# Graph network layers with DFT convolution, message passing and gated update

A Trainium2 kernel in raw Bass, and a series of changes to it. Each change is traced through the code, then its result is given.

The first stage runs the NB batches through TURNS = NB + 11 turns: in turn i each engine runs its first_* function, and a block under `live(i, lag)` handles batch i - lag. Engines are ordered only by named semaphores through `Engine.wait_ge`, which leaves out a wait already covered by an earlier one on that engine; many fp32 products use high and low F32R parts in `mm3`. The second stage reloads the stored spectra into xl and multiplies them bin by bin, with its p2 buffers laid over the p1 buffers of the first stage; `first_stage_done`, `last_spectra_stored` and the waits of `load_first_spectra` separate the two. The staging buffers for weights (st_w0 to s2m) share bytes with ms, ax, nm, uvh and uv in the same way. The third stage takes pairs of batches through inverse transforms in PSUM banks 4 to 7, branch sums, gate products in banks 0 to 3, and output stores.

## The inputs

The reference program's inputs, by name, type and shape:

~~~text
x: float32 [64, 256, 256]
adj: float32 [64, 256, 256]
L0_gnn_W: float32 [256, 256]
L0_gnn_b: float32 [256]
L1_gnn_w_se: float32 [3, 256]
L1_gnn_b_se: float32 [3]
L1_gnn_conv1_w: float32 [256, 256, 1]
L1_gnn_bn1_g: float32 [256]
L1_gnn_bn1_b: float32 [256]
L1_gnn_bn1_m: float32 [256]
L1_gnn_bn1_v: float32 [256]
L1_gnn_conv2_w: float32 [256, 256, 17]
L1_gnn_bn2_g: float32 [256]
L1_gnn_bn2_b: float32 [256]
L1_gnn_bn2_m: float32 [256]
L1_gnn_bn2_v: float32 [256]
L1_gnn_w_msg: float32 [256, 256]
L1_gnn_b_msg: float32 [256]
L1_gnn_w_ih: float32 [768, 512]
L1_gnn_b_ih: float32 [768]
L1_gnn_w_hh: float32 [768, 256]
L1_gnn_b_hh: float32 [768]
~~~

## The kernel

This version passes the check below. Parts that the changes do not touch are left out, as marked.

~~~python
import math
from contextlib import ExitStack
import numpy as np
import concourse.bass as bass
from concourse import mybir
F32 = mybir.dt.float32
F32R = mybir.dt.float32r
ACT = mybir.ActivationFunctionType
ALU = mybir.AluOpType
AX_X = mybir.AxisListType.X
NT = 80
NF = NT // 2
TILE = 64
EPS = 1e-5
TINY = 1e-30
def bins():
    return [(0, False), (NF, False)] + [(f, im) for f in range(1, NF) for im in (False, True)]
def spectrum_rows(s, inverse=False):
    out = []
    for f, im in bins():
        v = -np.sin(2 * np.pi * f * s / NT) if im else np.cos(2 * np.pi * f * s / NT)
        out.append(v * ((1.0 if f in (0, NF) else 2.0) / NT) if inverse else v)
# ... lines 23 to 28 left out
REACHED = ((0, 72), (0, 136), (56, 200), (120, 256), (184, 256))
GT_COLUMNS = sum(end - first for first, end in REACHED)
# ... lines 31 to 46 left out
class Place:
    def __init__(self, nc, at):
        self.nc, self.at = nc, at
    def __call__(self, name, shape, dt=F32):
        t = self.nc.alloc_sbuf_tensor_at(name, shape, dt, offset=self.at)
        self.at += -(-4 * math.prod(shape[1:]) // 32) * 32
        return t
    def hl(self, name, shape):
        return [self(f"{name}{h}", shape, F32R) for h in "hl"]
class Engine:
    def __init__(self, e):
        self.e, self.past = e, {}
    def wait_ge(self, sem, v):
        if v > self.past.get(sem.name, 0):
            self.past[sem.name] = v
            self.e.wait_ge(sem, v)
def mm3(lhs, rhs, o, first, last, pairs):
    n = 3 * len(pairs)
    i = 0
    for l, r in pairs:
        for a, c in ((0, 0), (0, 1), (1, 0)):
            yield lhs[a][l], rhs[c][r], o, first and i == 0, last and i == n - 1
            i += 1
def multiply(e, steps):
    for l, r, o, start, stop in steps:
        done = e.matmul(o, l, r, start=start, stop=stop, skip_group_check=True)
    return done
NAMES = """
half one ident_in col_in eye2_in w0_in b0_in tt_in w1_in se_in bm_in ft_in gt_in tap0 tap1 s2t
consts crs diag rows normrow w1s chi clo ones taps
ldx0 ldx1 lda0 lda1 lat0 lat1 st0 ag0a ag0 deg0 degm rs0 dd sd sbias hd ah agg aghi aglo
out0 u x2 sx20 sx21 st1 ag1a ag1 rs1 n1b xn xnt xt sxt xxhi xxlo s uvf uvh uv cm0 cm1 tcm0 tcm1 h1 mshi mslo
dist af am axhi axlo nmp nm snm dft0 dft1 xe0 xe1 sxa0 sxa1 sxb0 sxb1
unit wev wevd lxh0 lxh1 xsum xhi xlo wsum wpart whi0 whi wlo frq com mt ye sy0 sy1 sy2 sy3
lwg0 lwg1 lwg2 lwg3 lwg4 lwg5 wghi wg ly0 ly1 ly2 ly3 lxn0 lxn1 lnm0 lnm1 nmhi nmlov nmlop xnhi xnlov xnlop
idf xct xchi xclo ghn gr gin gz gn tr v w nn tz dl e oo lx20 lx21 ot osb so0 so1
""".split()
def gnn_kernel(nc, x, adj, adjt, w0t, w1mt, wset, wgt, w2r, bc, cols, ftab, gtab, ttab, eye, out):
    NB = x.shape[0]
    NP, NG = NB // 2, NB // 4
    NW = -(-256 // 7)
    UNITS = 2 * -(-NW // 3)
# ... lines 89 to 93 left out
    x2_d = nc.dram_tensor("x2_d", (NB, 256, 256), F32, kind="Internal").ap()
    xh_d = nc.dram_tensor("xh_d", (128, 2, NF // 2, NG, 64), F32, kind="Internal").ap()
    xn_d = nc.dram_tensor("xn_d", (NP, 128, 2, 2, 256), F32, kind="Internal").ap()
    x2_v = x2_d.rearrange(blocked, n=2, i=32, h=2, k=32)
    y_d = nc.dram_tensor("y_d", (NB, 4 * NT, 256), F32, kind="Internal").ap()
    nm_d = nc.dram_tensor("nm_d", (NB, 128, 512), F32, kind="Internal").ap()
    with ExitStack() as ctx:
        S = {n: ctx.enter_context(nc.semaphore(n)) for n in NAMES}
        P = [ctx.enter_context(nc.psum_tensor(f"P{i}", [128, 512], F32)) for i in range(8)]
# ... lines 103 to 116 left out
        xnf = [third(f"xnf{i}", [128, 2, 2, 256]) for i in range(2)]
        nms = [third(f"nms{i}", [128, 2, 256]) for i in range(2)]
        xnx = [third.hl("xnx0", [128, 2, 512])]
        p1, p2, p3 = Place(nc, keep.at), Place(nc, keep.at), Place(nc, keep.at)
        ft = p1("ft", [128, 2 * NT])
        hd = [p1(f"hd{i}", [128, 2, 256]) for i in range(2)]
        ah = [p1(f"ah{i}", [128, 512]) for i in range(2)]
        w0 = p1.hl("w0", [128, 2, 256])
        w1m = p1.hl("w1m", [128, 2, 512])
        wse = p1.hl("wse", [128, 2, 128])
        b0 = p1("b0", [128, 256])
        b1m = p1("b1m", [128, 512])
        half = p1("half", [128, 4])
        guard = p1("guard", [128, 4])
        s2t = p1("s2t", [119, NW])
        sm = [p1(f"sm{i}", [128, 64]) for i in range(7)]
        ag = p1.hl("ag", [128, 512])
        xn = p1("xn", [128, 2, 256])
        xt = p1("xt", [128, 512])
        xx = p1.hl("xx", [128, 512])
        p1.at = spectra_at = keep.at + 40960
        xs = [p1(f"x{i}", [128, 2, 256]) for i in range(5)]
        a_ = [p1(f"a{i}", [128, 2, 256]) for i in range(2)]
        eye2 = p1("eye2", [128, 512])
        at = [p1(f"at{i}", [128, 512]) for i in range(7)]
        x2 = [p1(f"x2{i}", [128, 2, 256]) for i in range(2)]
        uvf = p1("uvf", [128, 2, 256])
        stage = Place(nc, p1.at)
        st_w0 = stage("st_w0", [128, 2, 256])
        st_w1 = stage("st_w1", [128, 2, 512])
        st_se = stage("st_se", [128, 2, 128])
        ones = stage("ones", [128, 128])
        diag = stage("diag", [128, 6, 128])
        s1r = stage("s1r", [128, 256])
        s2r = stage("s2r", [128, 7 * NW])
        s2m = stage("s2m", [119, NW, 7])
        ms = p1.hl("ms", [128, 2, 256])
        ax = p1.hl("ax", [128, 512])
        nm = p1("nm", [128, 512])
        uvh = p1("uvh", [128, 2, 256], F32R)
        uv = p1("uv", [128, 2, 256], F32R)
        tcm = p1("tcm", [128, 2, 512])
        h1 = [p1(f"h1{i}", [128, 2, 256]) for i in range(2)]
        af = p1("af", [128, 512])
        xst = [p1(f"xst{i}", [128, 2, NT, 16]) for i in range(2)]
        wf.append(p2("wf1", [128, 20, 2, 256]))
        assert p2.at == spectra_at
        xl = [p2(f"xl{i}", [128, 32, 64]) for i in range(2)]
        xh = [p2.hl(f"xh{i}", [128, 2, 2, 256]) for i in range(3)]
        wh = [p2.hl(f"wh{i}", [128, 2, 2, 256]) for i in range(3)]
        xsum = [p2(f"xsum{i}", [128, 2, 256]) for i in range(3)]
        wsum = [p2(f"wsum{i}", [128, 2, 256]) for i in range(3)]
        mt = [p2(f"mt{i}", [128, 256]) for i in range(2)]
        yo = [p2(f"yo{i}", [128, 512]) for i in range(4)]
        xnx.append(p3.hl("xnx1", [128, 2, 512]))
        yt = [p3(f"yt{i}", [128, 5, 128]) for i in range(4)]
        nmx = [p3.hl(f"nmx{i}", [128, 2, 512]) for i in range(2)]
        xct = [p3(f"xct{i}", [128, 2, 256]) for i in range(2)]
        xcx = [p3.hl(f"xcx{i}", [128, 2, 2, 256]) for i in range(2)]
# ... lines 176 to 183 left out
        TURNS = NB + 11
        def loaded(b, ring):
            return 16 * (b // ring + 1)
        def parts(b):
            return min(7, 256 - 7 * b)
        def live(i, lag, n=NB):
            return 0 <= i - lag < n
        def load_x(e, b):
            e.wait_ge(S["st0"], b - 1)
            e.wait_ge(S["x2"], b - 4)
            e.e.dma_start(xs[b % 5][:, :, :], x_v[b]).then_inc(S[f"ldx{b % 2}"], 16)
        def load_adj(e, b):
            e.wait_ge(S["deg0"], b - 1)
            e.e.dma_start(a_[b % 2][:, :, :], adj_v[b]).then_inc(S[f"lda{b % 2}"], 16)
        def load_adjt(e, b):
            e.wait_ge(S["ah"], b - 1)
            e.wait_ge(S["am"], b - 6)
            e.e.dma_start(at[b % 7][:, :].rearrange("p (t m) -> p t m", t=2), adjt_v[b]).then_inc(
                S[f"lat{b % 2}"], 16)
        def store_spectra(e, k):
# ... lines 204 to 208 left out
        def first_sync(e, i):
# ... lines 210 to 232 left out
            if live(i, 8, NW):
                j = i - 8
                n = 17 * parts(j)
                e.wait_ge(S["taps"], j - 1)
                e.e.dma_start(taps[0:n, j, :], w2r[119 * j:119 * j + n]).then_inc(S[f"tap{j % 2}"], 16)
        def spectrum_out(e, b, c):
            g, j = b // 4, b % 4
# ... lines 240 to 245 left out
        def relu(e, b):
# ... lines 247 to 249 left out
            e.e.activation(h1[b % 2][:, :, :], tcm[:, :, 0:256], ACT.Relu).then_inc(S["h1"], 1)
        def first_scalar(e, i):
            if live(i, 5):
                b = i - 5
# ... lines 254 to 256 left out
                e.wait_ge(S["s"], b)
                e.e.copy(xx[0][:, :], xt[:, :]).then_inc(S["xxhi"], 1)
            if live(i, 6):
                b = i - 6
# ... lines 261 to 333 left out
        def agg_low(e, b):
            e.wait_ge(S["aghi"], b + 1)
            e.wait_ge(S["out0"], b)
            e.e.tensor_tensor(ag[1][:, :], P[AG][:, :], ag[0][:, :], ALU.subtract).then_inc(S["aglo"], 1)
# ... lines 338 to 447 left out
        def moments(e, m, base, done):
            mv = m[:, base + 12:base + 16].rearrange("p (t s) -> p s t", t=2)
            e.e.tensor_tensor(m[:, base + 16:base + 18], guard[:, 0:2], mv[:, 0, :], ALU.subtract)
            e.e.tensor_tensor(m[:, base + 18:base + 20], guard[:, 2:4], mv[:, 1, :], ALU.add).then_inc(done, 1)
        def first_gpsimd(e, i):
            if live(i, 4):
                b = i - 4
                m = sm[b % 7]
                e.wait_ge(S["ag1"], b + 1)
                moments(e, m, 40, S["ag1a"])
                e.wait_ge(S["ag1a"], b + 1)
                e.e.tensor_tensor(m[:, 36:38], m[:, 58:60], half[:, 0:2], ALU.pow).then_inc(S["rs1"], 1)
                e.wait_ge(S["rs1"], b + 1)
                e.e.tensor_tensor(m[:, 38:40], m[:, 56:58], m[:, 36:38], ALU.mult).then_inc(S["n1b"], 1)
            if live(i, 1):
                b = i - 1
                m = sm[b % 7]
                e.wait_ge(S["ag0"], b + 1)
                moments(e, m, 0, S["ag0a"])
                e.wait_ge(S["ag0a"], b + 1)
                e.wait_ge(S["degm"], b + 1)
                e.e.tensor_tensor(m[:, 26:30], m[:, 18:22], half[:, 0:4], ALU.pow).then_inc(S["rs0"], 1)
                e.wait_ge(S["rs0"], b + 1)
                e.e.tensor_tensor(m[:, 30:32], m[:, 28:30], m[:, 24:26], ALU.mult).then_inc(S["dd"], 1)
                e.wait_ge(S["dd"], b + 1)
                e.e.tensor_tensor(m[:, 32:34], m[:, 26:28], m[:, 30:32], ALU.mult).then_inc(S["sd"], 1)
                e.wait_ge(S["sd"], b + 1)
                e.e.tensor_tensor(m[:, 34:36], m[:, 16:18], m[:, 32:34], ALU.mult).then_inc(S["sbias"], 1)
            if live(i, 10, NW):
                j = i - 10
                e.wait_ge(S[f"tap{j % 2}"], loaded(j, 2))
                e.wait_ge(S["s2t"], 2)
                n = 17 * parts(j)
                e.e.tensor_scalar(taps[0:n, j, :], taps[0:n, j, :], s2t[0:n, j:j + 1], None,
                                  ALU.mult).then_inc(S["taps"], 1)
            if live(i, 6):
                b = i - 6
                e.wait_ge(S["af"], b + 1)
                e.wait_ge(S[f"lat{b % 2}"], loaded(b, 2))
                e.e.tensor_tensor(af[:, :], af[:, :], at[b % 7][:, :], ALU.mult).then_inc(S["am"], 1)
                e.wait_ge(S["axhi"], b + 1)
                e.wait_ge(S["nmp"], b)
                e.e.tensor_tensor(ax[1][:, :], af[:, :], ax[0][:, :], ALU.subtract).then_inc(S["axlo"], 1)
        def first_tensor(e, i):
            if live(i, 3):
# ... lines 493 to 496 left out
                e.wait_ge(S["xe1"], b - 4)
                e.wait_ge(S["clo"], 1)
                for n in range(2):
                    t = multiply(e.e, mm3([{f: h[:, f * 256 + n * 128:f * 256 + n * 128 + 128] for f in range(2)}
# ... lines 501 to 532 left out
                e.wait_ge(S["af"], b)
                for m in range(2):
                    t = e.e.matmul(P[DIST][:, m * 256:m * 256 + 256], uv[0:96, 0, m * 128:m * 128 + 128],
                                   uv[0:96, 1, :], start=True, stop=True, skip_group_check=True)
                t.then_inc(S["dist"], 1)
            if live(i, 5):
                b = i - 5
                e.wait_ge(S["xxhi"], b + 1)
                e.wait_ge(S["xxlo"], b + 1)
                e.wait_ge(S["clo"], 3)
                multiply(e.e, mm3([{c: h[:, c, :] for c in range(2)} for h in wse],
                                  [{c: h[:, c * 256:c * 256 + 256] for c in range(2)} for h in xx],
                                  P[SXN][:, 0:256], True, True, [(0, 0), (1, 1)])).then_inc(S["s"], 1)
            if live(i, 7):
                b = i - 7
                e.wait_ge(S["h1"], b + 1)
                e.wait_ge(S["ft_in"], 16)
                for c, k in ((0, DFT), (1, OUT0)):
                    if c == 1:
                        e.wait_ge(S["u"], min(b + 5, NB))
                    e.wait_ge(S[f"xe{c}"], b)
                    for n in range(2):
                        t = e.e.matmul(P[k][:, n * 2 * NT:n * 2 * NT + 2 * NT], h1[b % 2][:, n, c * 128:c * 128 + 128],
                                       ft[:, :], start=True, stop=True, skip_group_check=True)
                    t.then_inc(S[f"dft{c}"], 1)
            if live(i, 5):
                b = i - 5
                for k, n, name, freed in ((CM1, 1, "cm1", "tcm1"), (CM0, 0, "cm0", "tcm0")):
                    e.wait_ge(S[freed], b)
                    multiply(e.e, mm3([{c: h[:, c * 256 + n * 128:c * 256 + n * 128 + 128] for c in range(2)}
                                       for h in xx],
                                      [{c: h[:, c, :] for c in range(2)} for h in w1m],
                                      P[k][:, :], True, True, [(0, 0), (1, 1)])).then_inc(S[name], 1)
            if live(i, 4):
                b = i - 4
                e.wait_ge(S["xn"], b + 1)
                e.wait_ge(S["ident_in"], 16)
# ... lines 570 to 582 left out
        ONE_BANK, EARLY = 6, 10
        UNITS_INSIDE = {NB + 3: (1,), NB + 4: (3,), NB + 5: (5,)}
        UNITS_BEHIND = {NB + 2: (0,), NB + 3: (2,), NB + 4: (4,), NB + 5: (6, 7, 8, 9)}
        def unit_bank(n):
            return AG if n < ONE_BANK else 4 + n % 4
        def units_out(e, n):
            e.wait_ge(S["wevd"], min(n, EARLY))
            e.wait_ge(S["wev"], n - EARLY)
        def filter_unit(e, n):
            part = n // UNITS
            c, j0, turns = unit_parts(n)
            k = unit_bank(n)
            e.wait_ge(S["taps"], NW)
            e.wait_ge(S["tt_in"], 16)
            if n < ONE_BANK:
                e.wait_ge(S["aglo"], NB)
                e.wait_ge(S["wevd"], n)
            else:
                for name in ("aglo", "uvf", "xxlo", "tcm0", "tcm1"):
                    e.wait_ge(S[name], NB)
                units_out(e, max(n - 3, ONE_BANK))
            for m in range(turns):
# ... lines 605 to 625 left out
        AHEAD = 4
        def units_in(f, chunk):
# ... lines 628 to 633 left out
            return range(first + n * m // 18, first + n * (m + 1) // 18)
        def load_groups(e, q, first, end):
            for c in range(2):
                e.e.dma_start(xl[q % 2][:, 16 * c + first:16 * c + end, :],
                              xh_d[:, c, q, first:end, :]).then_inc(
                                  S[f"lxh{q % 2}"], 16)
        def load_first_spectra(e):
            for name in ("x2", "hd", "deg0", "ah"):
                e.wait_ge(S[name], NB)
            e.wait_ge(S["sxa0"], 32 * (NG // 2))
            e.wait_ge(S["sxa1"], 32 * (NG // 2 - 1))
# ... lines 645 to 656 left out
        def spectra_loaded(e, f):
            e.wait_ge(S[f"lxh{f // 2 % 2}"], 32 * (f // 4 + 2))
        def bin_of(f):
            return xl[f // 2 % 2][:, :, 32 * (f % 2):32 * (f % 2) + 32].rearrange("p g (q t) -> p q g t", q=2)
        def by_group(t):
            return t[:, :, :, :].rearrange("p q c (g t) -> p q (c g) t", g=16)
# ... lines 663 to 677 left out
        def weights_of(f):
            return wf[f // 10 % 2][:, 2 * (f % 10):2 * (f % 10) + 2, :, :]
        IN_PSUM = 31
        def first_part(f):
            return P[6 + f % 2][:, :].rearrange("p (c o) -> p c o", c=2)
# ... lines 683 to 703 left out
        def weights_lo(e, f):
            h, l = wh[f % 3]
            if f == 0:
                e.wait_ge(S["whi0"], 1)
                e.e.tensor_tensor(l[:, 0, :, :], weights_of(0)[:, 0, :, :], h[:, 0, :, :], ALU.subtract)
                e.wait_ge(S["whi"], 1)
                e.e.tensor_tensor(l[:, 1, :, :], weights_of(0)[:, 1, :, :], h[:, 1, :, :],
                                  ALU.subtract).then_inc(S["wlo"], 1)
                return
            e.wait_ge(S["whi"], f + 1)
            e.wait_ge(S["frq"], 2 * f - 4)
            if f < IN_PSUM:
                e.e.tensor_tensor(l[:, :, :, :], weights_of(f), h[:, :, :, :], ALU.subtract).then_inc(S["wlo"], 1)
                return
            e.wait_ge(S["wpart"], f + 1 - IN_PSUM)
            e.e.tensor_tensor(l[:, 0, :, :], first_part(f), h[:, 0, :, :], ALU.subtract)
            e.e.tensor_tensor(l[:, 1, :, :], weights_of(f)[:, 1, :, :], h[:, 1, :, :], ALU.subtract).then_inc(S["wlo"], 1)
        def main(chunk):
            return P[chunk]
        def common(chunk):
            return P[2 + chunk]
        def freq(e, f, chunk):
# ... lines 726 to 744 left out
            product(main(chunk)[:, 0:256], 1 if f else 0, 0)
            product(main(chunk)[:, 256:512], 0 if f else 1, 1).then_inc(S["frq"], 1)
        def common_out(e, f, chunk):
            n = 2 * f + chunk
# ... lines 749 to 768 left out
        def load_wg(e, c):
            e.wait_ge(S["whi"], 30)
            e.wait_ge(S["wlo"], 30)
            e.e.dma_start(raw_wg[c][:, :], wgt.rearrange("(k p) n -> k p n", p=128)[c]).then_inc(S[f"lwg{c}"], 16)
        def load_y(e, b):
            e.wait_ge(S["frq"], 2 * NF)
            e.wait_ge(S["idf"], b - 3)
            for n in (b // 32, b // 32 + 2):
                e.wait_ge(S[f"sy{n}"], 16 * (2 * NF // 4))
            for o in range(2):
                e.e.dma_start(yt[b % 4][64 * o:64 * o + 64, :, :], y_d[b].rearrange("(q p) o -> p q o", p=64)[
                    :, :, 128 * o:128 * o + 128]).then_inc(S[f"ly{b % 4}"], 16)
        def load_pair(e, p):
            e.wait_ge(S["whi"], 30)
            e.wait_ge(S["wlo"], 30)
            e.wait_ge(S["dl"], 2 * (p - 1))
            e.e.dma_start(xnf[p % 2][:, :, :, :], xn_d[p]).then_inc(S[f"lxn{p % 2}"], 16)
        def load_nm(e, b):
            e.wait_ge(S["whi"], 30)
            e.wait_ge(S["wlo"], 30)
            e.wait_ge(S["nmlov"], min(b - 1, 2))
            e.wait_ge(S["nmlop"], b - 3)
            e.e.dma_start(nms[b % 2][:, :, :].rearrange("p c t -> p (c t)"), nm_d[b]).then_inc(S[f"lnm{b % 2}"], 16)
        def out_tile(p, o, q):
            return x2l[p % 2][32 * q:32 * q + 32, o, :, :].rearrange("p n (j k) -> p n j k", k=32)
        def load_x2(e, p):
            e.wait_ge(S["frq"], 2 * NF)
            e.wait_ge(S[f"so{p % 2}"], 128 * (p // 2))
            for o in range(2):
                for q in range(4):
                    e.e.dma_start(out_tile(p, o, q), x2_v[p, o, q]).then_inc(S[f"lx2{p % 2}"], 16)
        def store_out_half(e, i, quarters):
            e.wait_ge(S["osb"], 2 * NP + i)
            for q in quarters:
                e.e.dma_start(out_v[NP - 1, 1, q][:, i], out_tile(NP - 1, 1, q)[:, i]).then_inc(
                    S[f"so{(NP - 1) % 2}"], 16)
        def store_out(e, p, o, quarters):
            e.wait_ge(S["osb"], 2 * p + o + 1)
            for q in quarters:
                e.e.dma_start(out_v[p, o, q], out_tile(p, o, q)).then_inc(S[f"so{p % 2}"], 16)
        WG = (4, 5, 2, 3, 0, 1)
# ... lines 810 to 814 left out
        def split_wg_lo(e, k):
            c = WG[k]
            e.wait_ge(S["wghi"], k + 1)
            e.wait_ge(S["unit"], 4 * UNITS)
            e.e.tensor_tensor(wg[1][:, c, :], raw_wg[c][:, :], wg[0][:, c, :], ALU.subtract).then_inc(S["wg"], 1)
        def split_nm_hi(e, b):
            p, n = b // 2, b % 2
# ... lines 822 to 824 left out
        def split_nm_lo(e, b, done):
# ... lines 826 to 828 left out
            e.wait_ge(S["gz"], 2 * (p - 1))
            e.e.tensor_tensor(o[1], nms[b % 2][:, :, :], o[0], ALU.subtract).then_inc(done, 1)
        def split_xn_hi(e, p):
            e.wait_ge(S[f"lxn{p % 2}"], loaded(p, 2))
            e.wait_ge(S["gz"], 2 * (p - 1))
            e.e.copy(xnx[p % 2][0][:, :, :],
                     xnf[p % 2][:, :, :, :].rearrange("p c i t -> p c (i t)")).then_inc(S["xnhi"], 1)
        def split_xn_lo(e, p, done):
            o = xnx[p % 2]
            e.wait_ge(S["xnhi"], p + 1)
            e.wait_ge(S["gz"], 2 * (p - 1))
            e.e.tensor_tensor(o[1][:, :, :], xnf[p % 2][:, :, :, :].rearrange("p c i t -> p c (i t)"),
                              o[0][:, :, :], ALU.subtract).then_inc(done, 1)
        def idft_bank(b, o):
            return 4 + 2 * (b % 2) + o
        def idft_columns(b):
            return 256 * (b // 2 % 2)
        def idft(e, b):
            e.wait_ge(S[f"ly{b % 4}"], 2 * loaded(b, 4))
            e.wait_ge(S["gt_in"], 16)
            e.wait_ge(S["xct"], b // 4 * 4)
            y = yt[b % 4]
            at = idft_columns(b)
            g = 0
            for q, (first, end) in enumerate(REACHED):
                for o in range(2):
                    rows = slice(64 * o, 64 * o + 64)
                    t = e.e.matmul(P[idft_bank(b, o)][:, at + first:at + end], y[rows, q, :], gt[rows, g:g + end - first],
                                   start=q == 0, stop=q == 4, skip_group_check=True)
                g += end - first
            t.then_inc(S["idf"], 1)
        def branch_sum(e, b):
            p, n = b // 2, b % 2
            t = xct[b % 2]
            e.wait_ge(S["idf"], (b // 4 + 1) * 4)
            at = idft_columns(b)
            e.wait_ge(S[f"lxn{p % 2}"], loaded(p, 2))
            e.wait_ge(S["xclo"], b - 1)
            e.wait_ge(S["xchi"], b - 1)
            for c in range(2):
                d = e.e.scalar_tensor_tensor(out=t[:, c, :], in0=P[idft_bank(b, c)][:, at:at + 256],
                                             scalar=b2[:, c:c + 1], in1=xnf[p % 2][:, c, n, :],
                                             op0=ALU.add, op1=ALU.add)
            d.then_inc(S["xct"], 1)
        def branch_lo(e, b):
            p, n = b // 2, b % 2
            t, o = xct[b % 2], xcx[p % 2]
            e.wait_ge(S["xchi"], b + 1)
            e.wait_ge(S["gz"], 2 * (p - 1))
            e.e.scalar_tensor_tensor(out=o[1][:, :, n, :], in0=t[:, :, :], scalar=0.0, in1=o[0][:, :, n, :],
                                     op0=ALU.max, op1=ALU.subtract).then_inc(S["xclo"], 1)
        def branch_vector(e, b):
            branch_sum(e, b)
            branch_lo(e, b)
        def branch_scalar(e, b):
            p, n = b // 2, b % 2
            e.wait_ge(S["xct"], b + 1)
            e.wait_ge(S["gz"], 2 * (p - 1))
            e.e.activation(xcx[p % 2][0][:, :, n, :], xct[b % 2][:, :, :], ACT.Relu).then_inc(S["xchi"], 1)
        HN, R, IN, Z = 0, 1, 2, 3
        LAST_Z = (Z, HN)
        def gate(e, p, o, k, n, blocks, first, last, at=0, end=512):
            xc = [h[:, :, :, :].rearrange("p c i t -> p c (i t)") for h in xcx[p % 2]]
            mov = [{**{c: xc[h][:, c, at:end] for c in range(2)},
# ... lines 893 to 895 left out
            return multiply(e.e, mm3(w, mov, P[k][:, 0:end - at], first, last, [(c, c) for c in blocks]))
        def gates_tensor(e, p, o, middle):
            n = 2 * p + o
            e.wait_ge(S["xnhi"], p + 1)
            e.wait_ge(S["xnlov"], 1)
            e.wait_ge(S["xnlop"], p)
            e.wait_ge(S["wg"], 2)
            e.wait_ge(S["ye"], 2 * NF - 1)
            e.wait_ge(S["gn"], n)
            if n != 1:
                gate(e, p, o, HN, 2, [4, 5], True, True).then_inc(S["ghn"], 1)
            e.wait_ge(S["ye"], 2 * NF)
            e.wait_ge(S["tr"], n)
            gate(e, p, o, R, 0, [4, 5], True, False)
            if n == 0:
                gate(e, p, o, Z, 1, [4, 5], True, False)
            e.wait_ge(S["wg"], 4)
            e.wait_ge(S["nmhi"], 2 * p + 2)
            e.wait_ge(S["nmlov"], 2)
            e.wait_ge(S["nmlop"], 2 * p)
            gate(e, p, o, R, 0, [2, 3], False, False)
            if n == 0:
                gate(e, p, o, Z, 1, [2, 3], False, False)
                middle()
                gate(e, p, o, IN, 2, [2, 3], True, False)
                e.wait_ge(S["gn"], 1)
                gate(e, p, 1, HN, 2, [4, 5], True, True).then_inc(S["ghn"], 1)
            e.wait_ge(S["wg"], 6)
            e.wait_ge(S["xchi"], 2 * p + 2)
            e.wait_ge(S["xclo"], 2 * p + 2)
            gate(e, p, o, R, 0, [0, 1], False, True).then_inc(S["gr"], 1)
            if n == 0:
                gate(e, p, o, IN, 2, [0, 1], False, True).then_inc(S["gin"], 1)
                gate(e, p, o, Z, 1, [0, 1], False, True).then_inc(S["gz"], 1)
                return
            e.wait_ge(S["w"], n)
            gate(e, p, o, IN, 2, [2, 3, 0, 1], True, True).then_inc(S["gin"], 1)
            e.wait_ge(S["tz"], n)
            if n == 2 * NP - 1:
                e.wait_ge(S["gn"], 2 * NP)
                for i, k in enumerate(LAST_Z):
                    gate(e, p, o, k, 1, [4, 5, 2, 3, 0, 1], True, True, 256 * i, 256 * i + 256).then_inc(S["gz"], 1)
                return
            gate(e, p, o, Z, 1, [4, 5, 2, 3, 0, 1], True, True).then_inc(S["gz"], 1)
# ... lines 940 to 962 left out
        def gates_vector(e, p, o, late):
# ... lines 964 to 983 left out
            e.e.scalar_tensor_tensor(out=oo[p % 2][:, o, :, :].rearrange("p i t -> p (i t)"), in0=tz[:, :],
                                     scalar=0.5, in1=nn[:, :], op0=ALU.mult, op1=ALU.add).then_inc(S["oo"], 1)
        def out_vector(e, p, o):
            n = 2 * p + o
# ... lines 988 to 993 left out
        def last_vector(e):
            p, n = NP - 1, 2 * NP - 1
            for i in range(2):
# ... lines 997 to 1000 left out
                e.e.scalar_tensor_tensor(out=tz[:, at:end], in0=tz[:, at:end], scalar=1.0, in1=tr[:, at:end],
                                         op0=ALU.add, op1=ALU.mult).then_inc(S["e"], 1)
                e.wait_ge(S["e"], n + 1 + i)
                e.e.scalar_tensor_tensor(out=o, in0=tz[:, at:end], scalar=0.5, in1=nn[:, at:end],
                                         op0=ALU.mult, op1=ALU.add).then_inc(S["oo"], 1)
                e.wait_ge(S["oo"], n + 1 + i)
                e.wait_ge(S["osb"], n)
# ... lines 1008 to 1011 left out
        def first_stage_done(e):
            for name in ("nm", "nmp", "axlo", "axhi", "h1", "mslo", "cm0", "cm1", "s", "xxlo"):
                e.wait_ge(S[name], NB)
            for name in ("sx20", "sx21"):
                e.wait_ge(S[name], 16 * (NB // 2))
            for name in ("sxt", "snm"):
                e.wait_ge(S[name], 16 * NB)
            for name in ("xe0", "xe1"):
                e.wait_ge(S[name], NB)
            for name in ("sxa0", "sxa1", "sxb0"):
                e.wait_ge(S[name], 32 * (NG // 2))
        def last_spectra_stored(e):
            e.wait_ge(S["sxb1"], 32 * (NG // 2))
        block = ctx.enter_context(nc.Block())
        WG_LOADS = {30: (0,), 31: (1,), 34: (2,), 36: (3,), 38: (4, 5)}
        WG_HIGHS = {32: 0, 33: 1, 36: 2, 38: 3}
        @block.sync
        def _(sync):
# ... lines 1030 to 1043 left out
            first_sync(e, 2)
            sync.dma_start(st_w1[:, :, :], w1mt.rearrange("(k p) n -> p k n", p=128)).then_inc(S["w1_in"], 16)
            sync.dma_start(st_se[:, :, :], wset.rearrange("(k p) n -> p k n", p=128)).then_inc(S["se_in"], 16)
            sync.dma_start(b1m[:, 256:512], bc[:, 1, :]).then_inc(S["bm_in"], 16)
# ... lines 1048 to 1052 left out
            for i in range(6, TURNS):
                first_sync(e, i)
                if i == NB + 2:
                    sync.dma_start(gt[:, :], gtab).then_inc(S["gt_in"], 16)
                if i == NB + 4:
                    load_first_spectra(e)
# ... lines 1059 to 1073 left out
                load_y(e, b)
            for p in range(2):
                load_x2(e, p)
            for p in range(NP):
                b = 2 * p
                if p + 1 < NP:
                    load_pair(e, p + 1)
                    load_nm(e, b + 2)
                    load_nm(e, b + 3)
                if p % 2 == 0 and b + 4 < NB:
                    for k in range(4):
                        load_y(e, b + 4 + k)
                if p:
                    store_out(e, p - 1, 1, range(4))
                if p and p + 1 < NP:
                    load_x2(e, p + 1)
                store_out(e, p, 0, range(4))
            store_out_half(e, 0, range(4))
            store_out_half(e, 1, range(2))
            for n in range(2):
                e.wait_ge(S[f"so{n}"], 128 * (NP // 2) + 64 * n)
        @block.scalar
        def _(scalar):
            e = Engine(scalar)
            for i in range(2):
                first_scalar(e, i)
            e.wait_ge(S["w0_in"], 16)
            scalar.copy(w0[0][:, :, :], st_w0[:, :, :]).then_inc(S["chi"], 1)
            first_scalar(e, 2)
            e.wait_ge(S["ident_in"], 16)
            e.wait_ge(S["consts"], 4)
            for n, k in enumerate((0, 1, 4, 5, 2, 3)):
                t = scalar.activation(diag[:, n, :], ident[:, :], ACT.Copy, scale=cold[:, k:k + 1])
            t.then_inc(S["diag"], 1)
            first_scalar(e, 3)
            e.wait_ge(S["rows"], 1)
            scalar.copy(s1r[:, :], P[CM1][:, 0:256])
            scalar.copy(b1m[:, 0:256], P[CM1][:, 256:512]).then_inc(S["normrow"], 1)
            e.wait_ge(S["w1s"], 1)
            scalar.copy(w1m[0][:, :, :], st_w1[:, :, :]).then_inc(S["chi"], 1)
            e.wait_ge(S["se_in"], 16)
            scalar.copy(wse[0][:, :, :], st_se[:, :, :]).then_inc(S["chi"], 1)
            e.wait_ge(S["rows"], 2)
            scalar.copy(s2r[:, 0:256], P[CM0][:, 0:256])
            scalar.copy(s2r[:, 256:7 * NW], P[CM0][:, 0:7 * NW - 256]).then_inc(S["normrow"], 1)
            first_scalar(e, 4)
            e.wait_ge(S["clo"], 3)
            e.wait_ge(S["s2t"], 2)
            for i in range(5, TURNS):
                first_scalar(e, i)
            for n in range(EARLY, UNITS):
                if n == UNITS - 6:
                    first_stage_done(e)
                    spectra_hi(e, 0)
                unit_out(e, n)
            for f in range(2):
                weights_hi(e, f)
            for n in range(UNITS, UNITS + 2):
# ... lines 1132 to 1171 left out
        def _(vector):
            e = Engine(vector)
            first_vector(e, 0)
            e.wait_ge(S["col_in"], 16)
            vector.tensor_scalar(cold[:, 20:24], col[:, 12:16], EPS, None, ALU.add).then_inc(S["consts"], 1)
            first_vector(e, 1)
            e.wait_ge(S["crs"], 1)
            vector.tensor_tensor(cold[:, 0:4], cold[:, 0:4], col[:, 0:4], ALU.mult).then_inc(S["consts"], 1)
            e.wait_ge(S["consts"], 2)
            vector.tensor_tensor(cold[:, 4:8], cold[:, 0:4], col[:, 8:12], ALU.mult).then_inc(S["consts"], 1)
            e.wait_ge(S["consts"], 3)
            vector.tensor_tensor(cold[:, 4:8], col[:, 4:8], cold[:, 4:8], ALU.subtract).then_inc(S["consts"], 1)
            first_vector(e, 2)
            vector.tensor_tensor(cold[:, 8:12], col[:, 16:20], col[:, 22:26], ALU.add).then_inc(S["consts"], 1)
            e.wait_ge(S["consts"], 5)
            vector.tensor_scalar(cold[:, 8:12], cold[:, 8:12], 0.5, None, ALU.mult)
            vector.tensor_scalar(cold[:, 12:14], col[:, 26:28], 0.5, None, ALU.mult)
            first_vector(e, 3)
            e.wait_ge(S["normrow"], 1)
            e.wait_ge(S["w1_in"], 16)
            for k in range(2):
                t = vector.tensor_tensor(st_w1[:, k, 0:256], st_w1[:, k, 0:256], s1r[:, :], ALU.mult)
            t.then_inc(S["w1s"], 1)
            first_vector(e, 4)
            e.wait_ge(S["chi"], 2)
            vector.tensor_tensor(w1m[1][:, :, :], st_w1[:, :, :], w1m[0][:, :, :], ALU.subtract).then_inc(S["clo"], 1)
            e.wait_ge(S["chi"], 3)
            vector.tensor_tensor(wse[1][:, :, :], st_se[:, :, :], wse[0][:, :, :], ALU.subtract).then_inc(S["clo"], 1)
            e.wait_ge(S["normrow"], 2)
            e.wait_ge(S["tt_in"], 16)
            vector.tensor_tensor(s2m[:, :, :], s2r[0:119, :].rearrange("p (j o) -> p j o", o=7),
                                 tt_w[:, 560:567].unsqueeze(1).broadcast_to((119, NW, 7)), ALU.mult).then_inc(S["s2t"], 1)
            e.wait_ge(S["s2t"], 1)
            vector.tensor_reduce(s2t[:, :], s2m[:, :, :], AX_X, ALU.add).then_inc(S["s2t"], 1)
            e.wait_ge(S["clo"], 3)
            e.wait_ge(S["s2t"], 2)
            for i in range(5, TURNS):
                first_vector(e, i)
            first_stage_done(e)
            weights_lo(e, 0)
            weights_lo(e, 1)
            last_spectra_stored(e)
            weights_sum(e, 1)
            for f in range(NF):
                freq_out(e, f, 0)
                if f == NF - 1:
# ... lines 1218 to 1245 left out
        def _(gpsimd):
            e = Engine(gpsimd)
            gpsimd.memset(half[:, :], -0.5)
            gpsimd.memset(guard[:, 0:2], 0.0)
            gpsimd.memset(guard[:, 2:4], EPS).then_inc(S["half"], 1)
            gpsimd.memset(ones[:, :], 1.0).then_inc(S["one"], 1)
            e.wait_ge(S["one"], 1)
            gpsimd.memset(uvf[32:64, 0, :], -0.5).then_inc(S["ones"], 1)
            e.wait_ge(S["ones"], 1)
            gpsimd.memset(uvf[64:96, 1, :], -0.5).then_inc(S["ones"], 1)
            e.wait_ge(S["half"], 1)
            e.wait_ge(S["ones"], 2)
            first_gpsimd(e, 1)
            e.wait_ge(S["consts"], 1)
            gpsimd.tensor_tensor(cold[:, 0:4], cold[:, 20:24], half[:, 0:4], ALU.pow).then_inc(S["crs"], 1)
            for i in range(2, 5):
                first_gpsimd(e, i)
            e.wait_ge(S["clo"], 3)
            e.wait_ge(S["s2t"], 2)
            for i in range(5, TURNS):
                first_gpsimd(e, i)
            first_stage_done(e)
            for f in range(NF):
                if f:
                    spectra_sum(e, f)
                if f == 1:
                    e.wait_ge(S["wlo"], 2)
                spectra_lo(e, f)
            e.wait_ge(S["xlo"], NF)
# ... lines 1275 to 1280 left out
        def _(tensor):
# ... lines 1282 to 1285 left out
            for i in range(4):
                first_tensor(e, i)
            e.wait_ge(S["diag"], 1)
            for n in range(4):
                t = tensor.matmul(P[CM1][:, n * 128:n * 128 + 128], ones[:, :], diag[:, n, :],
                                  start=True, stop=True, skip_group_check=True)
            t.then_inc(S["rows"], 1)
            for n in range(2):
                t = tensor.matmul(P[CM0][:, n * 128:n * 128 + 128], ones[:, :], diag[:, 4 + n, :],
                                  start=True, stop=True, skip_group_check=True)
            t.then_inc(S["rows"], 1)
            first_tensor(e, 4)
            e.wait_ge(S["normrow"], 2)
            for i in range(5, TURNS):
                first_tensor(e, i)
            for n in range(EARLY, UNITS + AHEAD):
                filter_unit(e, n)
            for name in ("xe0", "xe1", "nm", "af"):
                e.wait_ge(S[name], NB)
            for f in range(NF):
                for chunk in range(2):
                    freq(e, f, chunk)
                    for n in units_in(f, chunk):
                        filter_unit(e, n)
            units_out(e, 4 * UNITS)
            for p in range(NP):
                b, more = 2 * p, p + 1 < NP
                gates_tensor(e, p, 0, lambda: None if b else [idft(e, k) for k in range(4)])
                if p % 2 and more:
                    for k in range(4):
                        idft(e, b + 2 + k)
                gates_tensor(e, p, 1, lambda: None)
def kernel(**inputs):
    import concourse.bacc as bacc
    from concourse.bass_utils import run_bass_kernel_spmd
    a = {k: np.asarray(v) for k, v in inputs.items()}
    rows = lambda v: np.broadcast_to(v[None, :], (128, 256))
    wse = np.zeros((256, 128), np.float32)
    bse = np.zeros((128, 3), np.float32)
    for base, halves in ((0, ((0, 0), (0, -1), (-1, 0))), (32, ((0, 0), (0, -1))), (64, ((0, 0), (-1, 0)))):
        for k, half in enumerate(halves):
            rows_k = slice(base + 3 * k, base + 3 * k + 3)
            wse[:, rows_k] = a["L1_gnn_w_se"].T
            bse[rows_k, 0] = a["L1_gnn_b_se"]
            bse[rows_k, 1:3] = half
    by_part = lambda v: v.reshape(-1, 128).T
    arrays = {
        "x": a["x"],
        "adj": a["adj"],
        "adjt": a["adj"].transpose(0, 2, 1),
        "w0t": a["L0_gnn_W"].T,
        "w1mt": np.concatenate([a["L1_gnn_conv1_w"][:, :, 0].T, a["L1_gnn_w_msg"].T], axis=1),
        "wset": wse,
        "wgt": np.concatenate([a["L1_gnn_w_ih"].T, a["L1_gnn_w_hh"].T], axis=0),
        "w2r": a["L1_gnn_conv2_w"].transpose(0, 2, 1).reshape(256 * 17, 256),
        "bc": np.stack([rows(a[n]) for n in (
            "L0_gnn_b", "L1_gnn_b_msg")], axis=1),
        "cols": np.concatenate([by_part(a[n]) for n in (
            "L1_gnn_bn1_g", "L1_gnn_bn2_g", "L1_gnn_bn1_b", "L1_gnn_bn2_b", "L1_gnn_bn1_m", "L1_gnn_bn2_m",
            "L1_gnn_bn1_v", "L1_gnn_bn2_v", "L1_gnn_b_ih", "L1_gnn_b_hh")] + [bse], axis=1),
        "ftab": dft_table(),
        "gtab": idft_table(),
        "ttab": tap_table(),
        "eye": np.eye(256, dtype=np.float32).reshape(2, 128, 256).transpose(1, 0, 2).reshape(128, 512),
    }
    arrays = {f"in_{k}": np.ascontiguousarray(v) for k, v in arrays.items()}
    nc = bacc.Bacc("TRN2", target_bir_lowering=False, num_devices=1, dynamic_dma_scratch_size=8192)
    args = [nc.dram_tensor(n, v.shape, mybir.dt.from_np(v.dtype), kind="ExternalInput").ap()
            for n, v in arrays.items()]
    out = nc.dram_tensor("out", a["x"].shape, F32, kind="ExternalOutput").ap()
    gnn_kernel(nc, *args, out)
    r = run_bass_kernel_spmd(nc, [arrays], core_ids=[0])
    return r.results[0]["out"]
~~~

## The check

Each version is built for the chip and then run in the instruction-level simulator with its race detector on. The run must end, and the outputs must be finite and agree with the reference within bounds. A version can fail by a data race (a PSUM bank conflict among them), a semaphore race, a deadlock, NaN or inf, wrong values, a read of memory that it has not written, or a refusal by the build. The simulator fills memory that was never written with NaN and refuses most reads of bytes that still belong to an earlier tile.

## Change 1, to the kernel above

This one passes the check and is taken as given; some later changes start from it.

~~~diff
--- before.py
+++ after.py
@@ -73,7 +73,7 @@
     return done
 NAMES = """
 half one ident_in col_in eye2_in w0_in b0_in tt_in w1_in se_in bm_in ft_in gt_in tap0 tap1 s2t
-consts crs diag rows normrow w1s chi clo ones taps
+consts crs diag rows normrow w1s chi clo wlp ones taps
 ldx0 ldx1 lda0 lda1 lat0 lat1 st0 ag0a ag0 deg0 degm rs0 dd sd sbias hd ah agg aghi aglo
 out0 u x2 sx20 sx21 st1 ag1a ag1 rs1 n1b xn xnt xt sxt xxhi xxlo s uvf uvh uv cm0 cm1 tcm0 tcm1 h1 mshi mslo
 dist af am axhi axlo nmp nm snm dft0 dft1 xe0 xe1 sxa0 sxa1 sxb0 sxb1
@@ -123,6 +123,7 @@
         ah = [p1(f"ah{i}", [128, 512]) for i in range(2)]
         w0 = p1.hl("w0", [128, 2, 256])
         w1m = p1.hl("w1m", [128, 2, 512])
+        p1.at += 32
         wse = p1.hl("wse", [128, 2, 128])
         b0 = p1("b0", [128, 256])
         b1m = p1("b1m", [128, 512])
@@ -130,10 +131,11 @@
         guard = p1("guard", [128, 4])
         s2t = p1("s2t", [119, NW])
         sm = [p1(f"sm{i}", [128, 64]) for i in range(7)]
+        xx = p1.hl("xx", [128, 512])
+        p1.at += 32
         ag = p1.hl("ag", [128, 512])
         xn = p1("xn", [128, 2, 256])
         xt = p1("xt", [128, 512])
-        xx = p1.hl("xx", [128, 512])
         p1.at = spectra_at = keep.at + 40960
         xs = [p1(f"x{i}", [128, 2, 256]) for i in range(5)]
         a_ = [p1(f"a{i}", [128, 2, 256]) for i in range(2)]
@@ -162,7 +164,9 @@
         wf.append(p2("wf1", [128, 20, 2, 256]))
         assert p2.at == spectra_at
         xl = [p2(f"xl{i}", [128, 32, 64]) for i in range(2)]
+        p2.at += 32
         xh = [p2.hl(f"xh{i}", [128, 2, 2, 256]) for i in range(3)]
+        p2.at += 480
         wh = [p2.hl(f"wh{i}", [128, 2, 2, 256]) for i in range(3)]
         xsum = [p2(f"xsum{i}", [128, 2, 256]) for i in range(3)]
         wsum = [p2(f"wsum{i}", [128, 2, 256]) for i in range(3)]
@@ -539,7 +543,7 @@
                 b = i - 5
                 e.wait_ge(S["xxhi"], b + 1)
                 e.wait_ge(S["xxlo"], b + 1)
-                e.wait_ge(S["clo"], 3)
+                e.wait_ge(S["clo"], 2)
                 multiply(e.e, mm3([{c: h[:, c, :] for c in range(2)} for h in wse],
                                   [{c: h[:, c * 256:c * 256 + 256] for c in range(2)} for h in xx],
                                   P[SXN][:, 0:256], True, True, [(0, 0), (1, 1)])).then_inc(S["s"], 1)
@@ -557,6 +561,7 @@
                     t.then_inc(S[f"dft{c}"], 1)
             if live(i, 5):
                 b = i - 5
+                e.wait_ge(S["wlp"], 1)
                 for k, n, name, freed in ((CM1, 1, "cm1", "tcm1"), (CM0, 0, "cm0", "tcm0")):
                     e.wait_ge(S[freed], b)
                     multiply(e.e, mm3([{c: h[:, c * 256 + n * 128:c * 256 + n * 128 + 128] for c in range(2)}
@@ -1117,9 +1122,10 @@
             scalar.copy(s2r[:, 0:256], P[CM0][:, 0:256])
             scalar.copy(s2r[:, 256:7 * NW], P[CM0][:, 0:7 * NW - 256]).then_inc(S["normrow"], 1)
             first_scalar(e, 4)
-            e.wait_ge(S["clo"], 3)
+            first_scalar(e, 5)
+            e.wait_ge(S["clo"], 2)
             e.wait_ge(S["s2t"], 2)
-            for i in range(5, TURNS):
+            for i in range(6, TURNS):
                 first_scalar(e, i)
             for n in range(EARLY, UNITS):
                 if n == UNITS - 6:
@@ -1187,25 +1193,19 @@
             vector.tensor_scalar(cold[:, 8:12], cold[:, 8:12], 0.5, None, ALU.mult)
             vector.tensor_scalar(cold[:, 12:14], col[:, 26:28], 0.5, None, ALU.mult)
             first_vector(e, 3)
-            e.wait_ge(S["normrow"], 1)
-            e.wait_ge(S["w1_in"], 16)
-            for k in range(2):
-                t = vector.tensor_tensor(st_w1[:, k, 0:256], st_w1[:, k, 0:256], s1r[:, :], ALU.mult)
-            t.then_inc(S["w1s"], 1)
             first_vector(e, 4)
-            e.wait_ge(S["chi"], 2)
-            vector.tensor_tensor(w1m[1][:, :, :], st_w1[:, :, :], w1m[0][:, :, :], ALU.subtract).then_inc(S["clo"], 1)
             e.wait_ge(S["chi"], 3)
             vector.tensor_tensor(wse[1][:, :, :], st_se[:, :, :], wse[0][:, :, :], ALU.subtract).then_inc(S["clo"], 1)
+            first_vector(e, 5)
             e.wait_ge(S["normrow"], 2)
             e.wait_ge(S["tt_in"], 16)
             vector.tensor_tensor(s2m[:, :, :], s2r[0:119, :].rearrange("p (j o) -> p j o", o=7),
                                  tt_w[:, 560:567].unsqueeze(1).broadcast_to((119, NW, 7)), ALU.mult).then_inc(S["s2t"], 1)
             e.wait_ge(S["s2t"], 1)
             vector.tensor_reduce(s2t[:, :], s2m[:, :, :], AX_X, ALU.add).then_inc(S["s2t"], 1)
-            e.wait_ge(S["clo"], 3)
+            e.wait_ge(S["clo"], 2)
             e.wait_ge(S["s2t"], 2)
-            for i in range(5, TURNS):
+            for i in range(6, TURNS):
                 first_vector(e, i)
             first_stage_done(e)
             weights_lo(e, 0)
@@ -1258,11 +1258,20 @@
             first_gpsimd(e, 1)
             e.wait_ge(S["consts"], 1)
             gpsimd.tensor_tensor(cold[:, 0:4], cold[:, 20:24], half[:, 0:4], ALU.pow).then_inc(S["crs"], 1)
-            for i in range(2, 5):
+            for i in range(2, 4):
                 first_gpsimd(e, i)
-            e.wait_ge(S["clo"], 3)
+            e.wait_ge(S["normrow"], 1)
+            e.wait_ge(S["w1_in"], 16)
+            for k in range(2):
+                t = gpsimd.tensor_tensor(st_w1[:, k, 0:256], st_w1[:, k, 0:256], s1r[:, :], ALU.mult)
+            t.then_inc(S["w1s"], 1)
+            for i in range(4, 6):
+                first_gpsimd(e, i)
+            e.wait_ge(S["chi"], 2)
+            gpsimd.tensor_tensor(w1m[1][:, :, :], st_w1[:, :, :], w1m[0][:, :, :], ALU.subtract).then_inc(S["wlp"], 1)
+            e.wait_ge(S["clo"], 2)
             e.wait_ge(S["s2t"], 2)
-            for i in range(5, TURNS):
+            for i in range(6, TURNS):
                 first_gpsimd(e, i)
             first_stage_done(e)
             for f in range(NF):
~~~

## Change 2, to the kernel above

~~~diff
--- before.py
+++ after.py
@@ -841,32 +841,28 @@
                               o[0][:, :, :], ALU.subtract).then_inc(done, 1)
         def idft_bank(b, o):
             return 4 + 2 * (b % 2) + o
-        def idft_columns(b):
-            return 256 * (b // 2 % 2)
         def idft(e, b):
             e.wait_ge(S[f"ly{b % 4}"], 2 * loaded(b, 4))
             e.wait_ge(S["gt_in"], 16)
-            e.wait_ge(S["xct"], b // 4 * 4)
+            e.wait_ge(S["xct"], b - 1)
             y = yt[b % 4]
-            at = idft_columns(b)
             g = 0
             for q, (first, end) in enumerate(REACHED):
                 for o in range(2):
                     rows = slice(64 * o, 64 * o + 64)
-                    t = e.e.matmul(P[idft_bank(b, o)][:, at + first:at + end], y[rows, q, :], gt[rows, g:g + end - first],
+                    t = e.e.matmul(P[idft_bank(b, o)][:, first:end], y[rows, q, :], gt[rows, g:g + end - first],
                                    start=q == 0, stop=q == 4, skip_group_check=True)
                 g += end - first
             t.then_inc(S["idf"], 1)
         def branch_sum(e, b):
             p, n = b // 2, b % 2
             t = xct[b % 2]
-            e.wait_ge(S["idf"], (b // 4 + 1) * 4)
-            at = idft_columns(b)
+            e.wait_ge(S["idf"], b + 1)
             e.wait_ge(S[f"lxn{p % 2}"], loaded(p, 2))
             e.wait_ge(S["xclo"], b - 1)
             e.wait_ge(S["xchi"], b - 1)
             for c in range(2):
-                d = e.e.scalar_tensor_tensor(out=t[:, c, :], in0=P[idft_bank(b, c)][:, at:at + 256],
+                d = e.e.scalar_tensor_tensor(out=t[:, c, :], in0=P[idft_bank(b, c)][:, 0:256],
                                              scalar=b2[:, c:c + 1], in1=xnf[p % 2][:, c, n, :],
                                              op0=ALU.add, op1=ALU.add)
             d.then_inc(S["xct"], 1)
@@ -1080,14 +1076,15 @@
                     load_pair(e, p + 1)
                     load_nm(e, b + 2)
                     load_nm(e, b + 3)
-                if p % 2 == 0 and b + 4 < NB:
-                    for k in range(4):
-                        load_y(e, b + 4 + k)
+                    if b + 4 < NB:
+                        load_y(e, b + 4)
                 if p:
                     store_out(e, p - 1, 1, range(4))
                 if p and p + 1 < NP:
                     load_x2(e, p + 1)
                 store_out(e, p, 0, range(4))
+                if b + 5 < NB:
+                    load_y(e, b + 5)
             store_out_half(e, 0, range(4))
             store_out_half(e, 1, range(2))
             for n in range(2):
@@ -1310,10 +1307,10 @@
             units_out(e, 4 * UNITS)
             for p in range(NP):
                 b, more = 2 * p, p + 1 < NP
-                gates_tensor(e, p, 0, lambda: None if b else [idft(e, k) for k in range(4)])
-                if p % 2 and more:
-                    for k in range(4):
-                        idft(e, b + 2 + k)
+                gates_tensor(e, p, 0, lambda: None if b else (idft(e, 0), idft(e, 1)))
+                if more:
+                    idft(e, b + 2)
+                    idft(e, b + 3)
                 gates_tensor(e, p, 1, lambda: None)
 def kernel(**inputs):
     import concourse.bacc as bacc
~~~

The change gives each inverse transform columns 0 to 255 of its PSUM banks, handles batches in pairs instead of fours, and spreads the load_y calls accordingly. Two things are to be checked: whether the xct and idf waits keep idft and branch_sum off the same bank, and whether every load_y that idft needs is reached on the sync queue without waiting on later tensor work.

`idft_bank(b, o)` gives banks 4 and 5 to even batches and 6 and 7 to odd ones, so batch b shares its banks with the batches of its parity, the nearest being b - 2 and b + 2. branch_sum(b) waits for idf b + 1, raised by the last matmul of idft(b); matmuls complete in program order, as the Trainium skill states under "TensorE: Matmul & The Clock Gate". idft(b) waits for xct b - 1, raised by the second read of branch_sum(b - 2). So idft and branch_sum never meet in a bank. The xct waits are also already met: gates_tensor(p, 0) has waited for xchi 2p + 2, which needs xct 2p + 2, before idft(2p + 2) and idft(2p + 3).

The loop loads 4, 6, 8, … through `load_y(e, b + 4)` and 5, 7, 9, … through `load_y(e, b + 5)`, each once, 32 counts apiece. Iteration p asks for idf 2p + 1 and 2p + 2 and for osb 2p and 2p + 1; the gate products behind these end with gates_tensor(p, 0). Batches 2p + 4 and 2p + 5 are used only after gates_tensor(p + 1, 0), so each of these waits points to earlier tensor work. On vector, branch_sum(2p + 2) now waits for transforms behind gates_tensor(p, 0) for every p; for odd p it already does so in the kernel above.

Verdict: it passes the check.

Result: the version passed the check.

## Change 3, on top of change 2

~~~diff
--- before.py
+++ after.py
@@ -1076,8 +1076,9 @@
                     load_pair(e, p + 1)
                     load_nm(e, b + 2)
                     load_nm(e, b + 3)
-                    if b + 4 < NB:
-                        load_y(e, b + 4)
+                if p % 2 == 0 and b + 4 < NB:
+                    for k in range(4):
+                        load_y(e, b + 4 + k)
                 if p:
                     store_out(e, p - 1, 1, range(4))
                 if p and p + 1 < NP:
~~~

The change replaces the load_y of batch b + 4 in each iteration with four load_y calls in every even iteration, and keeps the later load_y of batch b + 5. Two things are to be checked: whether each yt slot is filled exactly once per batch, so that the ly counts match what idft waits for, and whether the idf waits ahead of store_out can always be met.

At p = 0 the new branch issues load_y for batches 4, 5, 6 and 7. Behind `store_out(e, p, 0, range(4))` the kept `load_y(e, b + 5)` issues batch 5 again, into the same `yt[1]` with the same ly1. Both calls ask for idf 2, so `Engine.wait_ge` leaves the second wait out, and no load_y waits on ly1. Of ly1, the idf waits of sync prove only the 32 counts of batch 1 that idft(1) saw. The Trainium skill, under "DMA: Bandwidth & Descriptors", says one queue does not order two DMAs, so the second write of yt[1] races with the first.

These two copies carry equal bytes, so the order of the two writes alone would not harm a chip. The surplus counts would: batch 1 and two loads of batch 5 bring ly1 to 96, the count idft(9) waits for, before batch 9 is loaded. That comes later than the race at p = 0.

The idf waits reach 2p + 4 in even iterations. idft(2p + 3) follows gates_tensor(p, 0), whose inputs sync has already issued, so they are met and the run gets as far as the race.

Verdict: it fails with a data race.

Result: the version failed with a data race.

~~~text
RaceCondition: Single-core race (core 0)
WRITE(yt1_168) without proper synchronization with prior op WRITE(yt1_168) that updates ly1 to 48, but this WRITE only waited on ly1 >= 32. Both are SDMA packets (numbered per (queue, engine) ring, over the whole run, in the order their producers registered them): prior is packets on HWDGE queue of SP (qSPDynamicHW) engines 0,1,2,3,4,5,6,7,8,9,10,11,12,13,14,15 (#658 on engine 0); current is packets on HWDGE queue of SP (qSPDynamicHW) engines 0,1,2,3,4,5,6,7,8,9,10,11,12,13,14,15 (#668 on engine 0): same ring (engine 0), but no packet from #658 up to (not including) #668 carries DMB or WB, and [cut]
[cut]
~~~

## Change 4, to the kernel above

~~~diff
--- before.py
+++ after.py
@@ -1117,9 +1117,10 @@
             scalar.copy(s2r[:, 0:256], P[CM0][:, 0:256])
             scalar.copy(s2r[:, 256:7 * NW], P[CM0][:, 0:7 * NW - 256]).then_inc(S["normrow"], 1)
             first_scalar(e, 4)
-            e.wait_ge(S["clo"], 3)
+            first_scalar(e, 5)
+            e.wait_ge(S["clo"], 2)
             e.wait_ge(S["s2t"], 2)
-            for i in range(5, TURNS):
+            for i in range(6, TURNS):
                 first_scalar(e, i)
             for n in range(EARLY, UNITS):
                 if n == UNITS - 6:
~~~

The change runs first_scalar for turn 5 before the scalar engine's setup waits and lowers its clo wait from 3 to 2. Two things are to be checked: whether first_scalar(e, 5) writes no bytes of st_w1, st_se, s2r or s2m that vector has yet to read, and whether the waits on clo and s2t order the wse split's read of st_se before later scalar writes there.

From spectra_at, st_w1 (38912 to 43008) lies under ms[1] and ax[0], st_se (43008 to 44032) under ax[1], and s2r and s2m (48640 to 50752) under uvh and uv. Those tiles derive from the s and CM products, and tensor starts batch 0's s only at xxlo 1 and clo 3, with CM behind it. The low part of xx subtracts two tensors: ACTIVATE takes one, and first_gpsimd has no such line, so vector does it. In the kernel above scalar raises xxhi first in turn 5, behind vector's s2t, so vector cannot need it before its own turn 5, behind `e.wait_ge(S["s2t"], 2)`. Whatever first_scalar(e, 5) writes there follows vector's reads.

clo counts three splits, and 2 leaves out wse. The bytes of st_se belong to ax[1], which the axlo line on gpsimd writes from turn 6, behind gpsimd's own clo 3. On scalar, s2t 2 comes from an instruction behind the wse split in a strict FIFO queue ("PSUM — Partial Sum Buffer" in the Trainium skill). Vector raises these counts behind its turns 0 to 4, chi 3, normrow 2 and loads; in the kernel above scalar's turn 5 comes after them, so none of these needs that turn and the moved waits are met.

Verdict: it passes the check.

Result: the version passed the check.

## Change 5, on top of change 1

This one passes the check and is taken as given; a later change starts from it.

~~~diff
--- before.py
+++ after.py
@@ -152,7 +152,9 @@
         s1r = stage("s1r", [128, 256])
         s2r = stage("s2r", [128, 7 * NW])
         s2m = stage("s2m", [119, NW, 7])
+        p1.at += 32
         ms = p1.hl("ms", [128, 2, 256])
+        p1.at += 480
         ax = p1.hl("ax", [128, 512])
         nm = p1("nm", [128, 512])
         uvh = p1("uvh", [128, 2, 256], F32R)
@@ -164,9 +166,7 @@
         wf.append(p2("wf1", [128, 20, 2, 256]))
         assert p2.at == spectra_at
         xl = [p2(f"xl{i}", [128, 32, 64]) for i in range(2)]
-        p2.at += 32
         xh = [p2.hl(f"xh{i}", [128, 2, 2, 256]) for i in range(3)]
-        p2.at += 480
         wh = [p2.hl(f"wh{i}", [128, 2, 2, 256]) for i in range(3)]
         xsum = [p2(f"xsum{i}", [128, 2, 256]) for i in range(3)]
         wsum = [p2(f"wsum{i}", [128, 2, 256]) for i in range(3)]
~~~

## Change 6, to the kernel above

~~~diff
--- before.py
+++ after.py
@@ -123,6 +123,7 @@
         ah = [p1(f"ah{i}", [128, 512]) for i in range(2)]
         w0 = p1.hl("w0", [128, 2, 256])
         w1m = p1.hl("w1m", [128, 2, 512])
+        p1.at += 32
         wse = p1.hl("wse", [128, 2, 128])
         b0 = p1("b0", [128, 256])
         b1m = p1("b1m", [128, 512])
@@ -130,10 +131,11 @@
         guard = p1("guard", [128, 4])
         s2t = p1("s2t", [119, NW])
         sm = [p1(f"sm{i}", [128, 64]) for i in range(7)]
+        xx = p1.hl("xx", [128, 512])
+        p1.at += 32
         ag = p1.hl("ag", [128, 512])
         xn = p1("xn", [128, 2, 256])
         xt = p1("xt", [128, 512])
-        xx = p1.hl("xx", [128, 512])
         p1.at = spectra_at = keep.at + 40960
         xs = [p1(f"x{i}", [128, 2, 256]) for i in range(5)]
         a_ = [p1(f"a{i}", [128, 2, 256]) for i in range(2)]
@@ -150,7 +152,9 @@
         s1r = stage("s1r", [128, 256])
         s2r = stage("s2r", [128, 7 * NW])
         s2m = stage("s2m", [119, NW, 7])
+        p1.at += 32
         ms = p1.hl("ms", [128, 2, 256])
+        p1.at += 480
         ax = p1.hl("ax", [128, 512])
         nm = p1("nm", [128, 512])
         uvh = p1("uvh", [128, 2, 256], F32R)
@@ -162,7 +166,9 @@
         wf.append(p2("wf1", [128, 20, 2, 256]))
         assert p2.at == spectra_at
         xl = [p2(f"xl{i}", [128, 32, 64]) for i in range(2)]
+        p2.at += 32
         xh = [p2.hl(f"xh{i}", [128, 2, 2, 256]) for i in range(3)]
+        p2.at += 480
         wh = [p2.hl(f"wh{i}", [128, 2, 2, 256]) for i in range(3)]
         xsum = [p2(f"xsum{i}", [128, 2, 256]) for i in range(3)]
         wsum = [p2(f"wsum{i}", [128, 2, 256]) for i in range(3)]
~~~

The change moves xx ahead of ag and adds padding around wse, xx, ms and xh, leaving instructions and semaphores as they were. Two things are to be checked: whether xsum and wsum are written only after the stores from the xst bytes beneath them, and whether the shifted ms, ax, uvh and uv are written only after the last reads of the staging buffers they overlap.

From spectra_at, ax through xst move by 512, so xst[0] is 61952 to 72192 and xst[1] 72192 to 82432. Padding of 32 and 480 moves xsum to 66048 to 72192 and wsum to 72192 to 78336. xsum lies wholly in xst[0]; gpsimd calls spectra_sum only after `first_stage_done`, with sxa0 and sxb0 at 32 * (NG // 2). wsum lies wholly in xst[1]; vector also passes `last_spectra_stored`, which waits for sxb1, before `weights_sum(e, 1)`. Both hold.

ms becomes 36896 to 40992, ax 41472 to 45568, uvh 47616 to 49664 and uv 49664 to 51712, over staging that ends at 50752. uvh and uv come from the s product, ax from dist after it, and ms from the CM product behind s on tensor. s waits for `S["xxhi"]`, first raised in scalar's turn 5. Scalar enters that turn after clo 3 and s2t 2: all three splits have read st_w0, st_w1 and st_se, and vector has reduced s2m. It waited for w1s (s1r read) and rows 2 (ones and diag read) earlier still. Every write follows every staging read.

Verdict: it passes the check.

Result: the version passed the check.

## Change 7, on top of change 5

~~~diff
--- before.py
+++ after.py
@@ -166,7 +166,9 @@
         wf.append(p2("wf1", [128, 20, 2, 256]))
         assert p2.at == spectra_at
         xl = [p2(f"xl{i}", [128, 32, 64]) for i in range(2)]
+        p2.at += 32
         xh = [p2.hl(f"xh{i}", [128, 2, 2, 256]) for i in range(3)]
+        p2.at += 480
         wh = [p2.hl(f"wh{i}", [128, 2, 2, 256]) for i in range(3)]
         xsum = [p2(f"xsum{i}", [128, 2, 256]) for i in range(3)]
         wsum = [p2(f"wsum{i}", [128, 2, 256]) for i in range(3)]
~~~

The change adds 32 bytes of padding before xh and 480 before wh, which moves every later buffer of p2 up by 512 bytes. Two things are to be checked: whether xsum[2] and wsum[0] are written only after the stores from the xst bytes beneath them, and whether xh[2] and wh are written only after the last reads of the first-stage buffers they cover.

From spectra_at, xst[0] is 61952 to 72192 and xst[1] 72192 to 82432. The padding puts xsum[2] at 70144 to 72192, inside xst[0], and wsum[0] at 72192 to 74240, inside xst[1]. gpsimd runs spectra_sum after `first_stage_done`, which waits for sxa0, sxa1 and sxb0 at 32 * (NG // 2). Vector adds `last_spectra_stored`, sxb1 in full, before `weights_sum(e, 1)`. The stores beneath both buffers are done.

xh[2] is 32800 to 40992, over x2[1], uvf and ms. wh is 41472 to 66048, over ax, nm, uvh, uv, tcm, h1, af and the head of xst[0]. Scalar passes `first_stage_done` before `spectra_hi(e, 0)` and weights_hi, vector before weights_lo, gpsimd before spectra_lo. That function waits for sx20 and sx21 (stores of x2), axlo (af, and through it dist and uv), nmp (the count gpsimd itself awaits before overwriting ax[1]), nm and snm, h1 and mslo (readers of tcm), and xe0 and xe1 (behind the DFT of h1). Each covered tile has had its last read.

Verdict: it passes the check.

Result: the version passed the check.

## Change 8, on top of change 1

~~~diff
--- before.py
+++ after.py
@@ -131,11 +131,10 @@
         guard = p1("guard", [128, 4])
         s2t = p1("s2t", [119, NW])
         sm = [p1(f"sm{i}", [128, 64]) for i in range(7)]
-        xx = p1.hl("xx", [128, 512])
-        p1.at += 32
         ag = p1.hl("ag", [128, 512])
         xn = p1("xn", [128, 2, 256])
         xt = p1("xt", [128, 512])
+        xx = p1.hl("xx", [128, 512])
         p1.at = spectra_at = keep.at + 40960
         xs = [p1(f"x{i}", [128, 2, 256]) for i in range(5)]
         a_ = [p1(f"a{i}", [128, 2, 256]) for i in range(2)]
@@ -152,7 +151,9 @@
         s1r = stage("s1r", [128, 256])
         s2r = stage("s2r", [128, 7 * NW])
         s2m = stage("s2m", [119, NW, 7])
+        p1.at += 32
         ms = p1.hl("ms", [128, 2, 256])
+        p1.at += 480
         ax = p1.hl("ax", [128, 512])
         nm = p1("nm", [128, 512])
         uvh = p1("uvh", [128, 2, 256], F32R)
~~~

The change puts xx back after xt without its padding, and pads around ms so that ax through xst move up by 512 bytes. Two things are to be checked: whether ms, ax, uvh and uv are written only after gpsimd and vector have read st_w1, s1r, s2r and s2m, and whether xsum and wsum are written only after the stores from the xst bytes beneath them.

From spectra_at, ms is 36896 to 40992, ax 41472 to 45568, uvh 47616 to 49664, uv 49664 to 51712; st_w1 is 38912 to 43008, s1r 47616 to 48640, and s2r and s2m reach 50752. ms comes from the CM product, behind `e.wait_ge(S["wlp"], 1)`, gpsimd's last read of st_w1. ax needs dist of batch 0, which stands above s in a turn and so runs after that wait and after the clo 2 of batch 0's s. uvh needs s and xxhi, and scalar raises xxhi after w1s, gpsimd's read of s1r. In the version it starts from, uvh's second half already lies on s2r and both halves of uv on s2m, the first on s2r too. That version has no race, the instructions are the same, and no new pair of this kind arises. xx ends 384 bytes below spectra_at.

xst[0] now ends at 72192, where xst[1] starts. xsum, 66048 to 72192, is inside xst[0], and gpsimd writes it after sxa0 and sxb0 in `first_stage_done`. wsum, 72192 to 78336, is inside xst[1], and vector's first weights_sum follows sxa1 there and sxb1 in `last_spectra_stored`.

Verdict: it passes the check.

Result: the version passed the check.
